# A change to a kernel

A Trainium2 kernel in raw Bass for eight cores. Each change is traced through the code before it is run; then its result is given, and at the end why.

## The inputs

From the reference program:

~~~python
kernel_name = 'mk_vit_tower_cls_d1_tok_img4096_r4_7762e8'
~~~

The reference program's inputs, by name, type and shape, before any split over the cores:

~~~text
x: float32 [32, 128, 64, 2]
cls_tok: float32 [1, 1, 1024]
L0_tok_log_dt: float32 [128, 2]
L0_tok_Lambda: float32 [64, 2]
L0_attn_wq: float32 [1024, 1024]
L0_attn_wk: float32 [256, 1024]
L0_attn_wv: float32 [256, 1024]
L0_attn_wo: float32 [1024, 1024]
L0_ffn_bases: int8 [4, 1024, 1024]
L0_ffn_alphas: float32 [4, 1024, 1]
~~~

## The kernel

This version passes the check below. Parts that the changes do not touch are left out, as marked.

~~~python
import math
from contextlib import ExitStack
import numpy as np
import concourse.bass as bass
from concourse import mybir
F32 = mybir.dt.float32
F32R = mybir.dt.float32r
BF16 = mybir.dt.bfloat16
ALU = mybir.AluOpType
ACT = mybir.ActivationFunctionType
AX = mybir.AxisListType
P = 128
NCORES = 8
BATCH = 32
NB = BATCH // NCORES
T = 128
H = T
D = 1024
NS = 64
IC = D // P
# ... lines 21 to 24 left out
NA, NC, ND = 16, 8, 8
# ... lines 26 to 29 left out
MAGIC = 1.5 * 2.0**23
TURN = 6.283185
# ... lines 32 to 36 left out
PW = 256
# ... lines 38 to 40 left out
HC = 8
STEPS = H // HC
XK = 3
QUARTER = STEPS // 4
CW = 32
def host_constants(core):
# ... lines 47 to 49 left out
    e = np.concatenate([np.arange(ND), ND * np.arange(NC), NBT * ((np.arange(NA) + a_first) % NA)])
# ... lines 51 to 53 left out
    upper = [-TURN, half_pi, -TURN, 0, -1, 1, half_pi, 1, -1, root, EPS_LN]
    lower = [TURN, 0, -TURN, half_pi, 1, -1, half_pi, -1, 1, root, EPS_LN]
    signs = np.array([upper if x else lower for x in top], np.float32)
    c["small"] = np.concatenate([exps, signs], axis=1)
# ... lines 58 to 68 left out
def need(engine, semaphore, value):
    if value > 0:
        engine.wait_ge(semaphore, value)
def quarter_columns(t, blocks, quarter):
    return t[:, blocks, :].rearrange("p i (b q h) -> p i b q h", b=NB, q=4)[:, :, :, quarter, :]
def load_rows(sp, mem, io, steps, dst, loaded):
    for k in range(XK):
        sp.wait_ge(mem["tok_stored"][k], 16 * len(range(k, steps.stop, XK)))
# ... lines 77 to 100 stand in the diff
        dt = sb("dt", [P, 2, H])
        small = sb("small", [P, NSMALL])
        lam, exps, signs = small[:, 0:2], small[:, 2:2 + NE], small[:, 2 + NE:NSMALL]
        eshift = sb("eshift", [P, NE])
        g = sb("g", [P, 5])
        lam2 = sb("lam2", [P, 2])
        a = sb("a", [P, 2, H])
        turns = sb("turns", [P, H])
        z = sb("z", [P, 2, 2, H])
        SZ = {"D": H * ND, "C": H * NC, "A": H * NA}
        OFF = {"D": 0, "C": H * ND, "A": H * (ND + NC)}
        phase = sb("phase", [P, sum(SZ.values())])
# ... lines 113 to 117 left out
        A1 = sb("A1", [P, H * NA])
        early = lambda k, first, n: mem["stage"][k][:, first:first + n]
# ... lines 120 to 127 left out
        w1, w2 = early(1, 12 * H, H * NB), early(0, 0, H * NB)
# ... lines 129 to 135 left out
        whole = work[:].rearrange("p k n -> p (k n)")
        PAIRS = HC // 2
        xk = [(mem["last_tokens"] if i == (STEPS - 1) % XK else sb(f"xk{i}", [P, PAIRS * NBT]))[:, 0:PAIRS * NBT]
              for i in range(XK)]
# ... lines 140 to 155 left out
        bias = sb("p_bias", [P, 1])
        pW = [ctx.enter_context(nc.psum_tensor(f"pW{i}", [P, IC, P], F32)) for i in range(2)]
# ... lines 158 to 160 left out
        pD = ctx.enter_context(nc.psum_tensor("pD", [P, H * ND], F32))
        pU = ctx.enter_context(nc.psum_tensor("pU", [P, 512], F32))
        pG = ctx.enter_context(nc.psum_tensor("pG", [P, 512], F32))
# ... lines 164 to 170 left out
        wf_copied = sem("p_wf_copied")
# ... lines 172 to 179 left out
        turns_ready = sem("p_turns_ready")
        a_phase = sem("p_a_phase")
        a_round = sem("p_a_round")
# ... lines 183 to 185 left out
        a_reduced = sem("p_a_reduced")
        y_sin = sem("p_y_sin")
        half2_ready = sem("p_half2_ready")
        c_sin = sem("p_c_sin")
        d_abs = sem("p_d_abs")
        d_sin = sem("p_d_sin")
        a_abs = sem("p_a_abs")
# ... lines 193 to 199 stand in the diff
        g1_ready = sem("p_g1_ready")
        g2_ready = sem("p_g2_ready")
        g_ready = sem("p_g_ready")
        u_ready = sem("p_u_ready")
        multiplied = sem("p_multiplied")
        evicted = sem("p_evicted")
        tok_stored = mem["tok_stored"]
# ... lines 207 to 211 left out
        var_ready = sem("p_var_ready")
        rstd_ready = sem("p_rstd_ready")
        bias_ready = sem("p_bias_ready")
        rows_ready = sem("p_rows_ready")
# ... lines 216 to 222 stand in the diff
                return mem["ch"][:, i, :], mem["cl"][:, i, :], pX[half][:, 0:4 * CW].rearrange("p (i c) -> p i c", i=4)
            return (quarter_columns(mem["th"], i, t - 1), quarter_columns(mem["tl"], i, t - 1),
                    pX[half].rearrange("p (i h b) -> p i b h", i=4, b=NB))
        tile_rows = lambda t: slice(0, CW) if t == 0 else slice(0, P)
        grid = lambda v, ne: v.rearrange("p (h e) -> p h e", e=ne)
        E0 = {"D": 0, "C": ND, "A": ND + NC}
        NEXP = {"D": ND, "C": NC, "A": NA}
        part = lambda n: phase[:, OFF[n]:OFF[n] + SZ[n]]
        mpart = lambda n: mag[:, OFF[n]:OFF[n] + SZ[n]]
        D2, A2 = part("D"), part("A")
        A_CUTS = 4
        a_cut = lambda t, k: t[:, SZ["A"] // A_CUTS * k:SZ["A"] // A_CUTS * (k + 1)]
        def outer(v, n):
            e0, ne = E0[n], NEXP[n]
            return (v.unsqueeze(2).broadcast_to([P, H, ne]),
                    eshift[:, e0:e0 + ne].unsqueeze(1).broadcast_to([P, H, ne]))
        cut = lambda t, i, n: grid(t[:, i * HC * n:(i + 1) * HC * n], n)
# ... lines 240 to 242 left out
        def g_product(U, A, i):
            return (cut(U, i, NB).unsqueeze(3).broadcast_to([P, HC, NB, NA]),
                    cut(A, i, NA).unsqueeze(2).broadcast_to([P, HC, NB, NA]))
        b_view = lambda t: t.rearrange("p (h c d) -> p h c d", h=HC, c=NC)
        g_view = lambda t: t.rearrange("p (h c a) -> p h c a", h=HC, c=NB)
        @block.sync
        def _(sp):
            sp.dma_start(logdt[:], io["log_dt"].partition_broadcast(P)).then_inc(loaded, 16)
            sp.dma_start(alpha[0][:], io["alphas"]).then_inc(alpha_loaded, 16)
            sp.dma_start(delta[:], io["delta"]).then_inc(alpha_loaded, 16)
            sp.dma_start(w1[:], io["W"]).then_inc(w_loaded, 16)
            for half in range(2):
                there, here = slice(NS * half, NS * half + NS), slice(NS * (1 - half), NS * (1 - half) + NS)
                sp.dma_start(w2[there], io["W"][here]).then_inc(w_loaded, 16)
            def store_weights(p):
                sp.wait_ge(wf_copied, 2 * p + 2)
                sp.dma_start(io["wf"][p], wfs[p % 2][:]).then_inc(wf_stored[p % 2], 16)
            store_weights(0)
            store_weights(1)
# ... lines 262 to 268 stand in the diff
                    sp.wait_ge(wf_stored[q % 2], 32)
                    load_rows(sp, mem, io, steps, rows[q + 1], rows_loaded[q])
                else:
                    sp.wait_ge(turned, 2)
                    load_rows(sp, mem, io, steps if q == 2 else steps[:-1], mem["xn"][q - 2], mem["rows_loaded"][q - 2])
            for i in range(STEPS):
# ... lines 275 to 282 stand in the diff
                    n = PANEL_AFTER.index(i)
                    sp.dma_start(mem["stage"][n][:], io["panels"][n]).then_inc(mem["panel_loaded"][n], 16)
            load_quarter(3)
        @block.gpsimd
        def _(pool):
            G_ = nc.gpsimd
            def load_bases(c):
                need(pool, wf_ready, c - NBASE + 1)
                pool.dma_start(base[c % NBASE][:], io["bases"][:, PER * c:PER * (c + 1)]).then_inc(
                    base_loaded[c % NBASE], 16)
            G_.memset(mem["minus_half"][:], -0.5).then_inc(half_ready, 1)
            for c in range(NBASE):
                load_bases(c)
            pool.wait_ge(half_ready, 1)
            v = alpha_part[:].rearrange("p b r -> p (b r)")
            def make_pick(chunks):
                cols = slice(NPARTS * PER * chunks.start, NPARTS * PER * chunks.stop)
# ... lines 300 to 313 stand in the diff
                pool.wait_ge(c_sin, k + 1)
                G_.tensor_tensor(t[:], t[:], mpart("C"), ALU.mult).then_inc(scaled, 1)
# ... lines 316 to 326 stand in the diff
                    r = tile_rows(t)
                    pool.wait_ge(var_ready, t + 1)
# ... lines 329 to 342 stand in the diff
            act.wait_ge(loaded, 32)
            nc.scalar.activation(dt[:], logdt[:], ACT.Exp).then_inc(dt_ready, 1)
            act.wait_ge(z_ready, 1)
            nc.scalar.activation(tanh, z[:, :, 0, :], ACT.Tanh, scale=0.5).then_inc(tanh_ready, 1)
            act.wait_ge(a_ready, 1)
            def magnitudes(name):
                for e in range(NEXP[name]):
                    last = nc.scalar.activation(grid(mpart(name), NEXP[name])[:, :, e], a[:, 0, :], ACT.Exp,
                                                scale=eshift[:, E0[name] + e:E0[name] + e + 1])
                last.then_inc(mag_ready, 1)
            def copy_weights(n):
                p = n // 2
                act.wait_ge(wf_ready, n + 1)
                if n % 2 == 0:
                    need(act, wf_stored[p % 2], 16 * (p // 2))
                nc.scalar.activation(wfs[p % 2][:, :, P * (n % 2):P * (n % 2) + P], pW[min(n, LATE) % 2 if n < LATE else 1][:],
                                     ACT.Copy).then_inc(wf_copied, 1)
            act.wait_ge(tanh_ready, 1)
            nc.scalar.activation(tanh2, tanh[:, 1], ACT.Square).then_inc(tanh2_ready, 1)
            nc.scalar.activation(root2, tanh[:, 1], ACT.Square, scale=-math.sqrt(EPS_TOK) / 2,
                                 bias=signs[:, 9:10]).then_inc(tanh2_ready, 1)
            magnitudes("D")
            magnitudes("C")
            magnitudes("A")
            act.wait_ge(y_phase, 1)
            nc.scalar.activation(sin_y, phase_y[:], ACT.Sin, scale=TURN).then_inc(y_sin, 1)
            act.wait_ge(y_sin, 1)
# ... lines 370 to 375 stand in the diff
                nc.scalar.activation(t[:], t[:], ACT.Sin, scale=signs[:, 2 * k:2 * k + 1],
                                     bias=signs[:, 2 * k + 1:2 * k + 2]).then_inc(c_sin, 1)
            act.wait_ge(d_abs, 1)
# ... lines 379 to 392 stand in the diff
                act.wait_ge(multiplied, i + 1)
                need(act, tok_stored[i % XK], 16 * (i // XK))
                nc.scalar.activation(xk[i % XK], pK[i % 2], ACT.Copy).then_inc(evicted, 1)
                if i in CHUNK_AFTER:
                    copy_weights(CHUNK_AFTER[i])
                for t in after(i, 0):
# ... lines 399 to 408 left out
                    nc.scalar.activation(shift[r], total[r], ACT.Copy, scale=-1.0 / (32 * D)).then_inc(mean_ready, 1)
                    nc.scalar.activation(mean[r], total[r], ACT.Copy, scale=-1.0 / D).then_inc(mean_ready, 1)
                for t in after(i, SQUARE):
                    r = tile_rows(t)
                    act.wait_ge(mean_ready, 2 * t + 2)
                    nc.scalar.activation(unused[r], (mem["xc"] if t == 0 else rows[t])[r], ACT.Square, scale=1.0 / 32,
                                         bias=shift[r], accum_out=squares[r]).then_inc(squares_ready, 1)
                    act.wait_ge(squares_ready, t + 1)
                    nc.scalar.activation(var[r], squares[r], ACT.Identity, bias=signs[r, 10:11]).then_inc(var_ready, 1)
                for t in after(i, NORM):
                    r = tile_rows(t)
                    act.wait_ge(rstd_ready, t + 1)
                    nc.scalar.activation(bias[r], mean[r], ACT.Copy, scale=rstd[r]).then_inc(bias_ready, 1)
                    act.wait_ge(bias_ready, t + 1)
                    nc.scalar.activation(rows[t][r], (mem["xc"] if t == 0 else rows[t])[r], ACT.Identity, scale=rstd[r],
                                         bias=bias[r]).then_inc(rows_ready, 1)
                for t in after(i, HIGH):
                    for half in range(2):
                        act.wait_ge(turned, 2 * t + half + 1)
                        high, _, source = tile_parts(t, half)
                        nc.scalar.activation(high, source, ACT.Copy).then_inc(high_ready, 1)
                if i in SPLIT_AFTER:
                    k = SPLIT_AFTER.index(i)
# ... lines 432 to 438 stand in the diff
        def _(dve):
            n = [0]
            def link(ins):
                n[0] += 1
                ins.then_inc(chain, 1)
                dve.wait_ge(chain, n[0])
# ... lines 445 to 447 left out
            link(V.tensor_scalar(g[:, 0:1], lam[:, 0:1], 0.0, None, ALU.is_gt))
            for i in range(2):
                V.tensor_scalar(a[:, i, :], dt[:, i, :], lam[:, i:i + 1], None, ALU.mult)
            link(V.tensor_scalar(g[:, 4:5], g[:, 0:1], -2.0, 1.0, ALU.mult, ALU.add))
            link(V.tensor_scalar(z[:, 0], a[:], g[:, 4:5], None, ALU.mult))
# ... lines 453 to 455 left out
            link(V.tensor_scalar(g[:, 3:4], g[:, 0:1], -float(NBT * (NA - 1)), None, ALU.mult))
            for k, name in enumerate("DCA"):
                e = slice(E0[name], E0[name] + NEXP[name])
                last = V.tensor_scalar(eshift[:, e], exps[:, e], g[:, k + 1:k + 2], None, ALU.add)
            last.then_inc(a_ready, 1)
# ... lines 461 to 469 stand in the diff
            for k in range(NPARTS):
                last = V.tensor_copy(alpha_part[:, :, k], alpha[k][:])
                if k + 1 < NPARTS:
# ... lines 473 to 478 stand in the diff
            yv = pU[:].rearrange("p (s r h) -> p s r h", s=2, r=2)
            V.tensor_scalar(yv[:, 0], z[:, :, 1, :], 1.0 / TWO_PI, None, ALU.mult)
            link(V.tensor_scalar(yv[:, 1], z[:, :, 1, :], 0.5 / TWO_PI, None, ALU.mult))
            link(V.tensor_scalar(k_y, pU[:], MAGIC, MAGIC, ALU.add, ALU.subtract))
# ... lines 483 to 501 stand in the diff
            link(V.tensor_tensor(ws, half2, ps, ALU.mult))
            sv = two(sin_y[:, 0:2 * H])
            V.scalar_tensor_tensor(m[:, 1], ps, 0.5, sv, ALU.mult, ALU.mult)
            link(V.tensor_tensor(m[:, 0], tanh, ws, ALU.subtract))
            V.tensor_scalar(xs[:, 0], m[:, 1, 1], lam[:, 1:2], None, ALU.mult)
            link(V.tensor_scalar(xs[:, 1], m[:, 1, 1], lam[:, 0:1], None, ALU.mult))
            vs = ws
            V.scalar_tensor_tensor(vs[:, 0], m[:, 0, 1], lam[:, 0:1], xs[:, 0], ALU.mult, ALU.subtract)
            V.scalar_tensor_tensor(vs[:, 1], m[:, 0, 1], lam[:, 1:2], xs[:, 1], ALU.mult, ALU.add)
            u_den = ps[:, 1]
            link(V.tensor_scalar(u_den, tanh2, -1.0, 1.0, ALU.mult, ALU.add))
            link(V.tensor_tensor(u_den, half2[:, 1], u_den, ALU.mult))
            link(V.tensor_tensor(u_den, u_den, tanh2, ALU.add))
            link(V.scalar_tensor_tensor(den, u_den, lam2[:, 0:1], root2, ALU.mult, ALU.add))
            link(V.tensor_tensor(ps[:, 0], den, qs[:, 0], ALU.mult))
            link(V.reciprocal(inv, ps[:, 0]))
            V.tensor_tensor(qs[:, 1], inv, qs[:, 1], ALU.mult)
            V.tensor_tensor(xs, m[:, :, 0], vs[:, 0:1].broadcast_to([P, 2, H]), ALU.mult)
            link(V.tensor_tensor(cr[:], m[:, :, 0], vs[:, 1:2].broadcast_to([P, 2, H]), ALU.mult))
            V.tensor_tensor(cp[:, 0], xs[:, 0], cr[:, 1], ALU.add)
            link(V.tensor_tensor(cp[:, 1], xs[:, 1], cr[:, 0], ALU.subtract))
            F = ws
            link(V.tensor_tensor(F, cp[:], qs[:, 1:2].broadcast_to([P, 2, H]), ALU.mult))
            per_image = lambda t: t.unsqueeze(2).broadcast_to([P, H, NB])
            wv = lambda t: grid(t, NB)
            dve.wait_ge(w_loaded, 48)
            V.scalar_tensor_tensor(wv(pU[:]), per_image(F[:, 1]), signs[:, 8:9], wv(w1), ALU.mult, ALU.mult)
            link(V.tensor_tensor(wv(ut), wv(w2), per_image(F[:, 0]), ALU.mult))
            link(V.tensor_tensor(U2[:], pU[:], ut, ALU.subtract))
            V.scalar_tensor_tensor(wv(pU[:]), per_image(F[:, 0]), signs[:, 7:8], wv(w1), ALU.mult, ALU.mult)
            link(V.tensor_tensor(wv(ut), wv(w2), per_image(F[:, 1]), ALU.mult))
            V.tensor_tensor(pU[:], pU[:], ut, ALU.subtract).then_inc(u_ready, 1)
            dve.wait_ge(mag_ready, 3)
            dve.wait_ge(d_sin, 1)
            V.tensor_tensor(pD[:], pD[:], mpart("D"), ALU.mult).then_inc(d1_scaled, 1)
# ... lines 537 to 543 stand in the diff
                    high, low, source = tile_parts(t, half)
                    V.tensor_tensor(low, source, high.bitcast(F32), ALU.subtract).then_inc(low_ready, 1)
            for i in range(STEPS):
                if i == LOW_AFTER:
                    low_parts(0)
# ... lines 549 to 565 stand in the diff
            def weights(n):
                pe.wait_ge(pick_ready, 1 if n < 2 else 2)
                pe.wait_ge(base_loaded[n % NBASE], 16 * (n // NBASE + 1))
                need(pe, wf_copied, n - 1 if n < LATE else n)
                for b in range(PER):
                    for i in range(IC):
                        for k in range(NPARTS):
                            last = nc.tensor.matmul(pW[n % 2 if n < LATE else 1][:, i, OB * b:OB * (b + 1)],
                                                    base[n % NBASE][:, b, P * i:P * (i + 1)],
                                                    pick[:, NPARTS * (PER * n + b) + k, :],
                                                    start=(k == 0), stop=(k == NPARTS - 1))
# ... lines 577 to 584 stand in the diff
                pe.wait_ge(b2_ready, i + 1)
                pe.wait_ge(g_ready, i + 1)
                need(pe, evicted, i - 1)
                for q in range(PAIRS):
                    for k, b in enumerate((B1, B2)):
                        for r in range(2):
                            h = 2 * q + r
                            last = nc.tensor.matmul(pK[i % 2][64 * r:64 * r + NB * NA, q * NBT:(q + 1) * NBT],
                                                    G[u][:, h * NB * NA:(h + 1) * NB * NA],
                                                    b[u][:, h * NBT:(h + 1) * NBT], start=(k == 0), stop=(k == 1))
                last.then_inc(multiplied, 1)
                if i in CHUNK_AFTER:
                    weights(CHUNK_AFTER[i])
# ... lines 598 to 603 stand in the diff
                        r = tile_rows(t)
                        wide = r.stop
                        for k in range(4):
# ... lines 607 to 609 left out
                        last.then_inc(turned, 1)
# ... lines 611 to 616 left out
ITEMS = ("x", "cv", "cvt", "ck", "ckt", "v", "k", "q", "a", "o", "oc", "y", "f", "fc")
def schedule():
    x = lambda tile: [("x", tile, 0), ("x", tile, 1)]
    y = lambda tile: [("y", tile, 0), ("y", tile, 1)]
    s = [("ns", 2), ("n", 2), ("ns", 3), ("cv",), ("n", 3)] + x(2) + [("kp", 0)] + x(3) + [("kp", 1)]
# ... lines 622 to 640 left out
    for u in range(UNITS + 1):
        for j in range(4):
            if u >= 1:
                s += [("t", u - 1, j)]
            quarter = 4 * u + j - 1
            if 0 <= quarter < 4 * UNITS:
                s += [("ex", quarter // 4, quarter % 4)]
# ... lines 648 to 667 left out
    bank, before, latest, turn = {}, {}, {}, 0
# ... lines 669 to 677 left out
def place_of(panel):
    return panel % RING if panel < F_PANEL else RING if panel == F_PANEL else (panel - 1) % RING
def panel_of(step):
    kind = step[0]
    first = {"cv": V_PANEL, "v": V_PANEL, "ck": K_PANEL, "k": K_PANEL, "q": Q_PANEL, "o": O_PANEL, "f": F_PANEL, "fc": F_PANEL}
# ... lines 683 to 689 stand in the diff
        if step[0] in ITEMS:
            ITEM[step] = len(ITEM)
    LAST_USE = {}
    for step, number in ITEM.items():
# ... lines 694 to 699 left out
    with ExitStack() as ctx:
        sb = lambda n, s, d=F32: ctx.enter_context(nc.sbuf_tensor(n, s, d))
        sem = lambda n: ctx.enter_context(nc.semaphore(n))
        stage, panel_loaded = mem["stage"], mem["panel_loaded"]
# ... lines 704 to 718 left out
        with ExitStack() as early:
            QT = early.enter_context(nc.sbuf_tensor("QT", [P, IC, ROWS], F32))
# ... lines 721 to 725 left out
        V = sb("V", [P, NB, KVW // HD, VE])
# ... lines 727 to 739 left out
        pI = [ctx.enter_context(nc.psum_tensor(f"pI{i}", [P, ROWS], F32)) for i in range(2)]
        pS = [ctx.enter_context(nc.psum_tensor(f"pS{j}", [P, 4 * T], F32)) for j in range(2)]
        pT = [ctx.enter_context(nc.psum_tensor(f"pT{j}", [P, 4 * T], F32)) for j in range(2)]
        pO = [ctx.enter_context(nc.psum_tensor(f"pO{k}", [P, 4 * T], F32)) for k in range(2)]
        item_banks = pI + pT + pS
        outputs = [t[:, 0:8 * VE].rearrange("p (m i e) -> p m i e", i=2, e=VE) for t in pO]
        const_loaded = mem["const_loaded"]
        x_loaded = sem("x_loaded")
        chain = sem("vector_chain")
        var_ready = sem("var_ready")
# ... lines 750 to 755 left out
        split_high, split_low = mem["split_high"], mem["split_low"]
# ... lines 757 to 765 left out
        zeros_ready = sem("zeros_ready")
        exped = sem("exped")
        ecls_ready = sem("ecls_ready")
        pt_ready = sem("pt_ready")
        pt_copied = sem("pt_copied")
# ... lines 771 to 777 stand in the diff
        def parts_of(step):
            kind = step[0]
            if kind == "a":
                b, kb = UNIT[step[1]]
# ... lines 782 to 798 left out
        @block.sync
        def _(sp):
            load_rows(sp, mem, io, range(STEPS - 1, STEPS), xn[1], mem["rows_loaded"][1])
            for n in range(2, PANELS):
                sp.wait_ge(split_low, n - 1)
                need(sp, sum_ready, min(n - 2, F_PANEL - 1) - O_PANEL + 1)
                src = io["panels"][n] if n < F_PANEL else io["wf"][n - F_PANEL].rearrange("p i n -> p (i n)")
                sp.dma_start(stage[n % 2][:], src).then_inc(panel_loaded[n % 2], 16)
                if n == K_PANEL + 3:
                    for b in range(NB):
                        sp.dma_start(x[:, b, :], io["x_tok"][:, b, :]).then_inc(x_loaded, 16)
            stores = 0
            for step in SEQ:
                if step[0] == "f":
                    sp.wait_ge(item_taken, ITEM[step] + 1)
                    _, p, b = step
                    sp.dma_start(io["out"][b, :, panel_cols(p)], x[:, b, panel_cols(p)]).then_inc(stored, 16)
                    stores += 1
                elif step[0] == "fc":
                    sp.wait_ge(item_taken, ITEM[step] + 1)
                    sp.dma_start(io["out_cls"], xc[0:CW, 0:P]).then_inc(stored, 16)
                    stores += 1
            sp.wait_ge(stored, 16 * stores)
        def norm_rows(kind, tile):
            return slice(0, CW) if (kind, tile) == ("m", CLS) else slice(0, P)
# ... lines 824 to 829 stand in the diff
            for step in SEQ:
                kind = step[0]
                if kind in STATS:
                    i = NORMS[STATS[kind], step[1]]
                    rows = norm_rows(STATS[kind], step[1])
                    pool.wait_ge(var_ready, i + 1)
                    nc.gpsimd.tensor_tensor(rstd[i % 2][rows, :], mv[i % 2][rows, 1:2], minus_half[rows, :],
                                            ALU.pow).then_inc(rstd_ready, 1)
                if kind == "low" and step[1] not in VECTOR_SPLITS:
                    n = step[1]
                    pool.wait_ge(split_high, n + 1)
                    if n - 1 in VECTOR_SPLITS:
                        pool.wait_ge(split_low, n)
                    nc.gpsimd.tensor_tensor(wl[place_of(n)].rearrange("p i n -> p (i n)"), stage[n % 2][:],
                                            wh[place_of(n)].rearrange("p i n -> p (i n)").bitcast(F32),
                                            ALU.subtract).then_inc(split_low, 1)
                elif kind == "sums":
# ... lines 847 to 851 left out
                    of_head = stage[n % 2][:].rearrange("p (k m n) -> p k m n", k=2, m=GROUPS)
                    for m in range(1, GROUPS):
# ... lines 854 to 856 left out
                        nc.gpsimd.tensor_tensor(out, of_head[:, :, 0] if m == 1 else out, of_head[:, :, m],
                                                ALU.add).then_inc(done, 1)
                elif kind in ("k", "q"):
# ... lines 860 to 869 left out
                    nc.gpsimd.tensor_tensor(out, rc[r % 2][:], rs[r % 2][:],
                                            ALU.add if kind == "q" else ALU.subtract).then_inc(roped, 1)
        @block.scalar
        def _(act):
            for step in SEQ:
                kind = step[0]
                if kind == "split":
# ... lines 877 to 883 left out
                    nc.scalar.activation(wh[place_of(n)].rearrange("p i n -> p (i n)"), stage[n % 2][:],
                                         ACT.Copy).then_inc(split_high, 1)
# ... lines 886 to 888 left out
                elif kind == "a":
                    kb = UNIT[step[1]][1]
                    act.wait_ge(item_ready, ITEM[step] + 1)
                    nc.scalar.activation(parts_of(step)[0], source_of(step), ACT.Identity,
                                         bias=vcol[:, kb:kb + 1]).then_inc(high_ready, 1)
                elif kind == "ex":
# ... lines 895 to 897 left out
                    for m in range(4):
                        v = quarter_of(pr[par], j)[:, m, :]
                        last = nc.scalar.activation(v, v, ACT.Exp, scale=-1.0, bias=top[par][:, 4 * m + j:4 * m + j + 1])
# ... lines 901 to 909 left out
        @block.vector
        def _(dve):
            V_ = nc.vector
            n = [0]
            def link(ins):
                n[0] += 1
                ins.then_inc(chain, 1)
                dve.wait_ge(chain, n[0])
            def statistics(step):
# ... lines 919 to 928 left out
                link(last)
                need(dve, xn_ready, i - 1)
                link(V_.bn_aggr(mv[i % 2][rows, :], stats[i % 2][rows]))
                V_.tensor_scalar(mv[i % 2][rows, 1:2], mv[i % 2][rows, 1:2], EPS_LN, None, ALU.add).then_inc(var_ready, 1)
            def norm(step):
# ... lines 934 to 941 left out
                V_.tensor_scalar(xn[i % 2][rows, :], src[rows], mv[i % 2][rows, 0:1], rstd[i % 2][rows, :], ALU.subtract,
                                 ALU.mult).then_inc(xn_ready, 1)
            def rotary(step):
# ... lines 945 to 951 left out
                if step[0] == "k":
                    dve.wait_ge(item_taken, number + 1)
                    V_.tensor_scalar(rc[r % 2][:], rc[r % 2][:], kcls[:, step[1]:step[1] + 1], -1.0,
                                     ALU.subtract, ALU.mult).then_inc(key_ready, 1)
            for step in SEQ:
# ... lines 957 to 960 left out
                    statistics(step)
                elif kind in ("n", "m"):
                    norm(step)
# ... lines 964 to 969 stand in the diff
                                     wh[place_of(panel)].rearrange("p i n -> p (i n)").bitcast(F32),
                                     ALU.subtract).then_inc(split_low, 1)
                elif kind in ("x", "y", "a"):
# ... lines 973 to 975 left out
                    if kind == "a":
                        kb = UNIT[step[1]][1]
                        V_.scalar_tensor_tensor(lo, src, vcol[:, kb:kb + 1], hi.bitcast(F32), ALU.add,
                                                ALU.subtract).then_inc(item_taken, 1)
                    else:
                        V_.tensor_tensor(lo, src, hi.bitcast(F32), ALU.subtract).then_inc(item_taken, 1)
                elif kind == "sc":
# ... lines 983 to 988 left out
                    V_.tensor_tensor(v, four(pS[j % 2]), mask[:].unsqueeze(1).broadcast_to([P, 4, T]),
                                     ALU.add).then_inc(masked, 1)
# ... lines 991 to 993 left out
                elif kind == "on":
# ... lines 995 to 999 left out
                    link(V_.tensor_tensor(of_bank(sums), outputs[k][:, :, :, HD], of_bank(ecls), ALU.add))
                    link(V_.reciprocal(of_bank(rec), of_bank(sums)))
# ... lines 1002 to 1006 left out
                elif number is not None:
                    dve.wait_ge(item_ready, number + 1)
                    if kind in ("cv", "ck"):
                        dve.wait_ge(mem["tok_stored"][(STEPS - 1) % XK], 16 * len(range((STEPS - 1) % XK, STEPS, XK)))
                        V_.tensor_copy((vrow if kind == "cv" else krow)[:], bank[:, 0:KVW]).then_inc(item_taken, 1)
# ... lines 1012 to 1019 left out
                    elif kind == "v":
                        dve.wait_ge(item_taken, ITEM["cv",] + 1)
                        by_head = lambda t: t.rearrange("p (h d) -> p h d", d=HD)
                        V_.tensor_tensor(V[:, step[1], :, 0:HD], by_head(bank[:, 0:KVW]), by_head(vrow[:]),
                                         ALU.subtract).then_inc(item_taken, 1)
                    elif kind in ("k", "q"):
                        rotary(step)
                    elif kind in ("o", "f"):
# ... lines 1028 to 1031 left out
                        V_.tensor_tensor(res, bank[:, 0:PW], res, ALU.add).then_inc(item_taken, 1)
                    else:
# ... lines 1034 to 1036 left out
                        V_.tensor_tensor(res, bank[0:CW, 0:width], res, ALU.add).then_inc(item_taken, 1)
        @block.tensor
        def _(pe):
            pe.wait_ge(const_loaded, 48)
# ... lines 1041 to 1047 left out
            C = (ch, cl)
            def key_part(block, quarters):
                W = (wh[place_of(K_PANEL)], wl[place_of(K_PANEL)])
                out = item_banks[BANK["k", block]][:].rearrange("p (b q h) -> p b q h", b=NB, q=4)[:, :, quarters, :]
                rows = [t[:].rearrange("p i (b q h) -> p i b q h", b=NB, q=4)[:, :, :, quarters, :] for t in X]
                c = slice(P * block, P * block + P)
                return three(out, lambda k, i: W[k][:, i, c], lambda k, i: rows[k][:, i])
            def item(step):
# ... lines 1056 to 1059 left out
                panel = panel_of(step)
                if panel is not None:
                    pe.wait_ge(split_low, panel + 1)
                    W = (wh[place_of(panel)], wl[place_of(panel)])
# ... lines 1064 to 1071 left out
                                                   xn[NORMS[norm] % 2][0:rows, c:c + P], ident[0:rows, 0:rows])
                elif kind == "a":
                    u = step[1]
                    pe.wait_ge(on_done, 2 * u + 2)
# ... lines 1076 to 1081 stand in the diff
                    row = vrow if kind == "cvt" else krow
                    for kb in range(2):
                        last = nc.tensor.transpose(bank[:, P * kb:P * (kb + 1)], row[:, P * kb:P * (kb + 1)], ident[:])
                elif kind == "v":
# ... lines 1086 to 1108 left out
            for step in SEQ:
                kind = step[0]
                if kind in ITEMS:
# ... lines 1112 to 1117 stand in the diff
                    if j % 2 == 1:
                        continue
                    b, kb = UNIT[u]
                    if j == 0:
# ... lines 1122 to 1149 left out
def build(nc, io):
    with ExitStack() as ctx:
        io["x_tok"] = nc.dram_tensor("x_tok", [H, NB, D], F32, kind="Internal").ap()
        io["wf"] = nc.dram_tensor("wf", [D // PW, P, IC, PW], F32, kind="Internal").ap()
        mem = {"stage": [ctx.enter_context(nc.sbuf_tensor(f"stage{i}", [P, IC * PW], F32)) for i in range(2)],
               "panel_loaded": [ctx.enter_context(nc.semaphore(f"panel_loaded{i}")) for i in range(2)]}
        for name, shape in (("xc", [P, D]), ("ident", [P, P]), ("mask", [P, T]), ("rope", [P, 2 * T]), ("minus_half", [P, 1])):
            mem[name] = ctx.enter_context(nc.sbuf_tensor(name, shape, F32))
        with ExitStack() as early:
            mem["mag"] = early.enter_context(nc.sbuf_tensor("mag", [P, 2 * IC * PW], F32))
            mem["base"] = [early.enter_context(nc.sbuf_tensor(f"base{i}", [P, IC * ROWS], BF16)) for i in range(4)]
        for name, shape in (("w0", [P, 2, IC, PW]), ("th", [P, IC, ROWS]), ("tl", [P, IC, ROWS]), ("w1", [P, 2, IC, PW]),
                            ("ch", [P, IC, CW]), ("cl", [P, IC, CW])):
            mem[name] = ctx.enter_context(nc.sbuf_tensor(name, shape, F32R))
        mem["last_tokens"] = ctx.enter_context(nc.sbuf_tensor("last_tokens", [P, HC * NBT], F32))
        mem["xn"] = [ctx.enter_context(nc.sbuf_tensor(f"xn{i}", [P, D], F32)) for i in range(2)]
        for name in ("const_loaded", "xc_loaded", "split_high", "split_low"):
# ... lines 1167 to 1174 stand in the diff
    from concourse.bass_utils import run_bass_kernel_spmd
    lay = np.ascontiguousarray
    f = lambda a: np.asarray(a)
    heads = lambda w: w.reshape(2, 4, GROUPS, HD, -1).transpose(0, 2, 1, 3, 4).reshape(D, -1)
# ... lines 1179 to 1199 left out
    io = {}
    for name, a in cores[0].items():
        io[name] = nc.dram_tensor("in_" + name, a.shape, mybir.dt.from_np(a.dtype), kind="ExternalInput").ap()
    io["out"] = nc.dram_tensor("out_tokens", (NB, T, D), F32, kind="ExternalOutput").ap()
    io["out_cls"] = nc.dram_tensor("out_cls", (CW, P), F32, kind="ExternalOutput").ap()
    build(nc, io)
# ... lines 1206 to 1211 left out
~~~

## The check

Each version is built for the chip and then run in the instruction-level simulator with its race detector on. The run must end, and the outputs must be finite and agree with the reference within bounds. A version can fail by a data race, a semaphore race, a deadlock, NaN or inf, wrong values, a read of memory that it has not written, or a refusal by the build. The simulator fills memory that was never written with NaN and refuses most reads of bytes that still belong to an earlier tile.

## Change 1, to the kernel above

~~~diff
--- before.py
+++ after.py
@@ -77,24 +77,25 @@
     first, count = steps.start % QUARTER * HC * NB, len(steps) * HC * NB
     src = io["x_tok"][steps.start * HC:steps.stop * HC].rearrange("h b n -> (h b) n")
     sp.dma_start(dst[first:first + count, :], src).then_inc(loaded, 16)
-def prelude(nc, mem, io):
+def prelude(nc, mem, io, block, scope):
     CHUNKS = D // P
     PER = P // OB
     NBASE = 4
     DEEP = 3
-    LATE = 6
-    START = (0, 2 * QUARTER - 1, 3 * QUARTER - 1)
+    LATE = 5
+    START = (2, 2 * QUARTER - 1, 3 * QUARTER - 1)
     SQUARE, NORM, TURN_ROWS, HIGH, RSTD = 1, 2, 4, 5, 5
-    LOW_AFTER = 9
+    LOW_AFTER = 11
     after = lambda i, lag: [t for t, first in enumerate(START) if min(first + lag, STEPS - 1) == i]
     before = lambda i, lag: [t for t, first in enumerate(START) if min(first + lag, STEPS) == i]
-    PANEL_AFTER = (2, 6)
-    SPLIT_AFTER = (6, 10)
-    CHUNK_AFTER = {0: LATE, 2: LATE + 1}
-    STORE_AFTER = 3
+    PANEL_AFTER = (0, 2)
+    SPLIT_AFTER = (9, 11)
+    CHUNK_AFTER = {0: LATE, 1: LATE + 1, 3: LATE + 2}
+    STORE_AFTER = {1: 2, 5: 3}
+    A_QUARTERS = {1: 1, 4: 2, 7: 3}
     with ExitStack() as ctx:
         sb = lambda n, s, d=F32: ctx.enter_context(nc.sbuf_tensor(n, s, d))
-        sem = lambda n: ctx.enter_context(nc.semaphore(n))
+        sem = lambda n: scope.enter_context(nc.semaphore(n))
         NE = ND + NC + NA
         NSMALL = 2 + NE + 11
         logdt = sb("logdt", [P, 2, H])
@@ -193,7 +194,8 @@
         a_sin = sem("p_a_sin")
         d1_scaled = sem("p_d1_scaled")
         scaled = sem("p_scaled")
-        a_scaled = sem("p_a_scaled")
+        a1_scaled = sem("p_a1_scaled")
+        a2_scaled = sem("p_a2_scaled")
         chain = sem("p_vector_chain")
         b1_ready = sem("p_b1_ready")
         b2_ready = sem("p_b2_ready")
@@ -216,7 +218,7 @@
         turned = sem("p_turned")
         high_ready = sem("p_high_ready")
         low_ready = sem("p_low_ready")
-        block = ctx.enter_context(nc.Block())
+        mem["tokens_multiplied"], mem["tokens_evicted"], mem["early_low"] = multiplied, evicted, low_ready
         def tile_parts(t, half):
             i = slice(4 * half, 4 * half + 4)
             if t == 0:
@@ -262,7 +264,6 @@
             for name in ("ident", "mask", "rope"):
                 sp.dma_start(mem[name][:], io[name]).then_inc(mem["const_loaded"], 16)
             sp.dma_start(mem["xc"][:], io["cls"].partition_broadcast(P)).then_inc(mem["xc_loaded"], 16)
-            store_weights(2)
             def load_quarter(q):
                 steps = range(QUARTER * q, QUARTER * (q + 1))
                 if q < 2:
@@ -275,8 +276,8 @@
                 sp.wait_ge(evicted, i + 1)
                 dst = io["x_tok"][i * HC:(i + 1) * HC].rearrange("(q r) b (a p) -> (r b a) q p", r=2, p=NBT)
                 sp.dma_start(dst, xk[i % XK].rearrange("r (q p) -> r q p", p=NBT)).then_inc(tok_stored[i % XK], 16)
-                if i == STORE_AFTER:
-                    store_weights(3)
+                if i in STORE_AFTER:
+                    store_weights(STORE_AFTER[i])
                 if i % QUARTER == 0 and i > 0:
                     load_quarter(i // QUARTER - 1)
                 if i in PANEL_AFTER:
@@ -300,14 +301,14 @@
                 shape = [P, cols.stop - cols.start, OB]
                 G_.tensor_tensor(pick[:, cols], deltab[:].unsqueeze(1).broadcast_to(shape),
                                  v[:, cols].unsqueeze(2).broadcast_to(shape), ALU.mult).then_inc(pick_ready, 1)
+            pool.wait_ge(turns_ready, 1)
+            G_.tensor_tensor(grid(A2, NA), *outer(turns[:], "A"), ALU.mult).then_inc(a_phase, 1)
+            pool.wait_ge(a_round, 1)
+            G_.tensor_tensor(A2, A2, whole[:, 0:SZ["A"]], ALU.subtract).then_inc(a_reduced, 1)
             pool.wait_ge(parts_ready, 1)
             make_pick(range(0, 2))
             make_pick(range(2, CHUNKS))
-            pool.wait_ge(turns_ready, 1)
-            G_.tensor_tensor(grid(A2, NA), *outer(turns[:], "A"), ALU.mult).then_inc(a_phase, 1)
             load_bases(NBASE)
-            pool.wait_ge(a_round, 1)
-            G_.tensor_tensor(A2, A2, whole[:, 0:SZ["A"]], ALU.subtract).then_inc(a_reduced, 1)
             load_bases(NBASE + 1)
             pool.wait_ge(mag_ready, 1)
             for k, t in enumerate((C1, C2)):
@@ -316,11 +317,12 @@
                 load_bases(NBASE + 2 + k)
             pool.wait_ge(d_sin, 2)
             G_.tensor_tensor(D2, D2, mpart("D"), ALU.mult).then_inc(scaled, 1)
-            for t in range(2):
-                pool.wait_ge(a_sin, t + 1)
-                G_.tensor_tensor((A1[:], A2)[t], (A1[:], A2)[t], mpart("A"), ALU.mult).then_inc(a_scaled, 1)
+            def scale_a2(quarter):
+                v = a_cut(A2, quarter)
+                G_.tensor_tensor(v, v, a_cut(mpart("A"), quarter), ALU.mult).then_inc(a2_scaled, 1)
+            pool.wait_ge(a_sin, 2)
+            scale_a2(0)
             pool.wait_ge(scaled, 3)
-            pool.wait_ge(a_scaled, 2)
             pool.wait_ge(u_ready, 1)
             def norm_parts(i):
                 for t in before(i, RSTD):
@@ -329,14 +331,21 @@
                     G_.tensor_tensor(rstd[r], var[r], mem["minus_half"][r], ALU.pow).then_inc(rstd_ready, 1)
             for i in range(STEPS):
                 norm_parts(i)
+                if i in A_QUARTERS:
+                    scale_a2(A_QUARTERS[i])
                 need(pool, multiplied, i - DEEP + 1)
+                if i % (STEPS // A_CUTS) == 0:
+                    pool.wait_ge(a2_scaled, i // (STEPS // A_CUTS) + 1)
                 G_.tensor_tensor(b_view(B2[i % DEEP]), *b_product(C2, D2, i), ALU.mult).then_inc(b2_ready, 1)
                 G_.tensor_tensor(g_view(G2[i % DEEP]), *g_product(U2, A2, i), ALU.mult).then_inc(g2_ready, 1)
             norm_parts(STEPS)
-            pool.wait_ge(mem["split_high"], 2)
-            G_.tensor_tensor(mem["w1"][:, 1].rearrange("p i n -> p (i n)"), mem["stage"][1][:],
-                             mem["w1"][:, 0].rearrange("p i n -> p (i n)").bitcast(F32),
-                             ALU.subtract).then_inc(mem["split_low"], 1)
+            for k in range(2):
+                pool.wait_ge(mem["split_high"], k + 1)
+                if k == 1:
+                    pool.wait_ge(mem["split_low"], 1)
+                G_.tensor_tensor(mem[f"w{k}"][:, 1].rearrange("p i n -> p (i n)"), mem["stage"][k][:],
+                                 mem[f"w{k}"][:, 0].rearrange("p i n -> p (i n)").bitcast(F32),
+                                 ALU.subtract).then_inc(mem["split_low"], 1)
         @block.scalar
         def _(act):
             act.dma_start(small[:], io["small"]).then_inc(loaded, 16)
@@ -370,6 +379,8 @@
             nc.scalar.activation(half2, two(sin_y[:, 2 * H:4 * H]), ACT.Square).then_inc(half2_ready, 1)
             act.wait_ge(d_phase, 1)
             nc.scalar.activation(D1a[:], D2, ACT.Abs).then_inc(d_abs, 1)
+            act.wait_ge(a_reduced, 1)
+            nc.scalar.activation(A1[:], A2, ACT.Abs).then_inc(a_abs, 1)
             copy_weights(0)
             act.wait_ge(c_phase, 2)
             for k, t in enumerate((C1, C2)):
@@ -379,14 +390,11 @@
             nc.scalar.activation(pD[:], D1a[:], ACT.Sin, scale=-TURN, bias=signs[:, 6:7]).then_inc(d_sin, 1)
             nc.scalar.activation(D2, D2, ACT.Sin, scale=TURN).then_inc(d_sin, 1)
             copy_weights(1)
-            act.wait_ge(a_reduced, 1)
-            nc.scalar.activation(A1[:], A2, ACT.Abs).then_inc(a_abs, 1)
             act.wait_ge(a_abs, 1)
+            nc.scalar.activation(A1[:], A1[:], ACT.Sin, scale=-TURN, bias=signs[:, 6:7]).then_inc(a_sin, 1)
             copy_weights(2)
-            nc.scalar.activation(A1[:], A1[:], ACT.Sin, scale=-TURN, bias=signs[:, 6:7]).then_inc(a_sin, 1)
-            copy_weights(3)
             nc.scalar.activation(A2, A2, ACT.Sin, scale=TURN).then_inc(a_sin, 1)
-            for n in range(4, LATE):
+            for n in range(3, LATE):
                 copy_weights(n)
             n_var = [0]
             for i in range(STEPS):
@@ -432,7 +440,8 @@
                     act.wait_ge(mem["panel_loaded"][k], 16)
                     if k == 0:
                         act.wait_ge(scaled, 3)
-                        act.wait_ge(a_scaled, 2)
+                        act.wait_ge(a1_scaled, A_CUTS)
+                        act.wait_ge(a2_scaled, A_CUTS)
                     nc.scalar.activation(mem[f"w{k}"][:, 0].rearrange("p i n -> p (i n)"), mem["stage"][k][:],
                                          ACT.Copy).then_inc(mem["split_high"], 1)
         @block.vector
@@ -461,9 +470,11 @@
             dve.wait_ge(a_ready, 1)
             V.tensor_scalar(turns[:], a[:, 1, :], 1.0 / TWO_PI, None, ALU.mult).then_inc(turns_ready, 1)
             turns_p = pG[:, 0:H]
+            V.tensor_tensor(lam2[:, 0:1], lam[:, 0:1], lam[:, 0:1], ALU.mult)
+            V.tensor_tensor(lam2[:, 1:2], lam[:, 1:2], lam[:, 1:2], ALU.mult)
             link(V.tensor_scalar(turns_p, a[:, 1, :], 1.0 / TWO_PI, None, ALU.mult))
-            k_d, k_y, k_c = whole[:, 2048:3072], whole[:, 3072:3584], whole[:, 3584:4608]
-            k_a = whole[:, 0:SZ["A"]]
+            V.tensor_tensor(lam2[:, 0:1], lam2[:, 0:1], lam2[:, 1:2], ALU.add)
+            k_d, k_y = whole[:, 2048:3072], whole[:, 3072:3584]
             link(V.tensor_tensor(grid(pD[:], ND), *outer(turns_p, "D"), ALU.mult))
             dve.wait_ge(alpha_loaded, 32)
             V.tensor_copy(deltab[:], delta[:])
@@ -473,6 +484,8 @@
                     link(last)
                     link(V.tensor_tensor(alpha[k + 1][:], alpha[k][:], alpha_part[:, :, k], ALU.subtract))
             last.then_inc(parts_ready, 1)
+            dve.wait_ge(a_phase, 1)
+            V.tensor_scalar(whole[:, 0:SZ["A"]], A2, MAGIC, MAGIC, ALU.add, ALU.subtract).then_inc(a_round, 1)
             link(V.tensor_scalar(k_d, pD[:], MAGIC, MAGIC, ALU.add, ALU.subtract))
             V.tensor_tensor(D2, pD[:], k_d, ALU.subtract).then_inc(d_phase, 1)
             dve.wait_ge(z_ready, 1)
@@ -483,19 +496,17 @@
             V.tensor_tensor(phase_y[:], pU[:], k_y, ALU.subtract).then_inc(y_phase, 1)
             f_c = part("C")
             link(V.tensor_tensor(grid(f_c, NC), *outer(turns_p, "C"), ALU.mult))
-            link(V.tensor_scalar(k_c, f_c, MAGIC, MAGIC, ALU.add, ALU.subtract))
-            link(V.tensor_tensor(f_c, f_c, k_c, ALU.subtract))
+            halves = [f_c[:, 512 * k:512 * k + 512] for k in range(2)]
+            V.tensor_scalar(pU[:], halves[0], MAGIC, MAGIC, ALU.add, ALU.subtract)
+            link(V.tensor_scalar(pG[:], halves[1], MAGIC, MAGIC, ALU.add, ALU.subtract))
+            V.tensor_tensor(halves[0], halves[0], pU[:], ALU.subtract)
+            link(V.tensor_tensor(halves[1], halves[1], pG[:], ALU.subtract))
             for k, t in enumerate((C1, C2)):
                 V.scalar_tensor_tensor(t[:], f_c, signs[:, 4 + k:5 + k], f_c, ALU.mult, ALU.max).then_inc(c_phase, 1)
-            dve.wait_ge(a_phase, 1)
-            V.tensor_scalar(k_a, A2, MAGIC, MAGIC, ALU.add, ALU.subtract).then_inc(a_round, 1)
             ps = two(pU[:, 0:2 * H])
             qs = two(pU[:, 2 * H:4 * H])
             ws, xs = two(pG[:, 0:2 * H]), two(pG[:, 2 * H:4 * H])
             dve.wait_ge(tanh2_ready, 2)
-            V.tensor_tensor(lam2[:, 0:1], lam[:, 0:1], lam[:, 0:1], ALU.mult)
-            link(V.tensor_tensor(lam2[:, 1:2], lam[:, 1:2], lam[:, 1:2], ALU.mult))
-            V.tensor_tensor(lam2[:, 0:1], lam2[:, 0:1], lam2[:, 1:2], ALU.add)
             V.tensor_scalar(ps, tanh, 1.0, None, ALU.add)
             link(V.tensor_scalar(qs, tanh, -1.0, 1.0, ALU.mult, ALU.add))
             dve.wait_ge(half2_ready, 1)
@@ -537,7 +548,11 @@
             dve.wait_ge(u_ready, 1)
             dve.wait_ge(d1_scaled, 1)
             dve.wait_ge(scaled, 3)
-            dve.wait_ge(a_scaled, 1)
+            def scale_a1(quarter):
+                v = a_cut(A1[:], quarter)
+                V.tensor_tensor(v, v, a_cut(mpart("A"), quarter), ALU.mult).then_inc(a1_scaled, 1)
+            dve.wait_ge(a_sin, 1)
+            scale_a1(0)
             def low_parts(t):
                 for half in range(2):
                     dve.wait_ge(high_ready, 2 * t + half + 1)
@@ -549,17 +564,16 @@
                 u = i % DEEP
                 need(dve, multiplied, i - DEEP + 1)
                 need(dve, g_ready, i)
+                if i in A_QUARTERS:
+                    scale_a1(A_QUARTERS[i])
+                if i % (STEPS // A_CUTS) == 0:
+                    dve.wait_ge(a1_scaled, i // (STEPS // A_CUTS) + 1)
                 V.tensor_tensor(g_view(pG[:]), *g_product(pU[:], A1, i), ALU.mult).then_inc(g1_ready, 1)
                 V.tensor_tensor(b_view(B1[u]), *b_product(C1, pD, i), ALU.mult).then_inc(b1_ready, 1)
                 dve.wait_ge(g1_ready, i + 1)
                 dve.wait_ge(g2_ready, i + 1)
                 V.tensor_tensor(G[u], pG[:], G2[u], ALU.add).then_inc(g_ready, 1)
             low_parts(1)
-            dve.wait_ge(var_ready, len(START))
-            dve.wait_ge(mem["split_high"], 1)
-            V.tensor_tensor(mem["w0"][:, 1].rearrange("p i n -> p (i n)"), mem["stage"][0][:],
-                            mem["w0"][:, 0].rearrange("p i n -> p (i n)").bitcast(F32),
-                            ALU.subtract).then_inc(mem["split_low"], 1)
             low_parts(2)
         @block.tensor
         def _(pe):
@@ -577,8 +591,7 @@
                 last.then_inc(wf_ready, 1)
             for n in range(LATE):
                 weights(n)
-            pe.wait_ge(mem["const_loaded"], 48)
-            pe.wait_ge(wf_copied, LATE - 1)
+            pe.wait_ge(wf_copied, LATE)
             for i in range(STEPS):
                 u = i % DEEP
                 pe.wait_ge(b1_ready, i + 1)
@@ -598,6 +611,7 @@
                 for t in after(i, TURN_ROWS):
                     pe.wait_ge(rows_ready, t + 1)
                     if t == 0:
+                        pe.wait_ge(mem["const_loaded"], 48)
                         pe.wait_ge(wf_copied, CHUNKS)
                     for half in range(2):
                         need(pe, low_ready, 2 * (t - 1) + half + 1)
@@ -683,7 +697,7 @@
     if kind not in first:
         return None
     return first[kind] + (step[1] // 2 if kind == "q" else step[1] if kind in ("o", "f") else 0)
-def transformer(nc, mem, io):
+def transformer(nc, mem, io, block):
     SEQ = schedule()
     ITEM = {}
     for step in SEQ:
@@ -771,7 +785,6 @@
         pv_done = sem("pv_done")
         on_done = sem("on_done")
         stored = sem("stored")
-        block = ctx.enter_context(nc.Block())
         tile_cols = lambda b: slice(T * b, T * (b + 1))
         panel_cols = lambda p: slice(PW * p, PW * (p + 1))
         four = lambda bank: bank[:].rearrange("p (i t) -> p i t", i=4)
@@ -824,6 +837,8 @@
         @block.gpsimd
         def _(pool):
             pool.wait_ge(const_loaded, 48)
+            for k in range(XK):
+                pool.wait_ge(mem["tok_stored"][k], 16 * len(range(k, STEPS, XK)))
             nc.gpsimd.memset(V[:, :, :, HD:VE], 1.0).then_inc(ones_ready, 1)
             for t in pr:
                 nc.gpsimd.memset(t[:].rearrange("p (n k) -> p n k", k=TZ)[:, :, T:TZ], 0.0).then_inc(zeros_ready, 1)
@@ -964,6 +979,8 @@
                 elif kind == "low" and step[1] in VECTOR_SPLITS:
                     panel = step[1]
                     dve.wait_ge(split_high, panel + 1)
+                    if panel == 2:
+                        dve.wait_ge(split_low, 2)
                     if panel - 1 not in VECTOR_SPLITS:
                         dve.wait_ge(split_low, panel)
                     V_.tensor_tensor(wl[place_of(panel)].rearrange("p i n -> p (i n)"), stage[panel % 2][:],
@@ -1076,6 +1093,9 @@
                     for i in range(4):
                         last = nc.tensor.transpose(bank[:, i * T:(i + 1) * T], ob[u % 2][:, i * T:(i + 1) * T], ident[:])
                 elif kind in ("cv", "ck"):
+                    if kind == "cv":
+                        pe.wait_ge(mem["early_low"], 2)
+                        pe.wait_ge(mem["tokens_evicted"], STEPS)
                     last = three(bank[:, 0:KVW], lambda k, i: C[k][:, i, 0:1].broadcast_to([P, P]), lambda k, i: W[k][:, i, :])
                 elif kind in ("cvt", "ckt"):
                     pe.wait_ge(item_taken, ITEM[kind[:2],] + 1)
@@ -1112,6 +1132,7 @@
                     item(step)
                 elif kind == "kp":
                     pe.wait_ge(split_low, K_PANEL + 1)
+                    pe.wait_ge(mem["early_low"], 6)
                     key_part(step[1], KEY_PARTS[0])
                 elif kind == "sc":
                     _, u, j = step
@@ -1167,8 +1188,9 @@
             mem[name] = ctx.enter_context(nc.semaphore(name))
         mem["tok_stored"] = [ctx.enter_context(nc.semaphore(f"tok_stored{i}")) for i in range(XK)]
         mem["rows_loaded"] = [ctx.enter_context(nc.semaphore(f"rows_loaded{i}")) for i in range(2)]
-        prelude(nc, mem, io)
-        transformer(nc, mem, io)
+        block = ctx.enter_context(nc.Block())
+        prelude(nc, mem, io, block, ctx)
+        transformer(nc, mem, io, block)
 def kernel(x, cls_tok, L0_tok_log_dt, L0_tok_Lambda, L0_attn_wq, L0_attn_wk, L0_attn_wv, L0_attn_wo,
            L0_ffn_bases, L0_ffn_alphas):
     import concourse.bacc as bacc
~~~

### Trace

1. The diff, in order.
 - `prelude` takes `block, scope`. Its semaphores live in `scope`; its SBUF and PSUM tensors still end with `ctx`.
 - LATE 6→5, START[0] 0→2, LOW_AFTER 9→11, and new PANEL/SPLIT/CHUNK/STORE tables.
 - `a_scaled` becomes `a1_scaled` and `a2_scaled`, each in four quarters.
 - SP issues weight stores 2 and 3 inside the loop.
 - Pool runs the A phase before the picks, scales A2 by quarter, and makes both early low splits.
 - ACT moves `Abs` of A and the weight copies.
 - DVE moves lam2 and a_round, rounds C through pU and pG, scales A1 by quarter, and loses the w0 split.
 - PE waits `wf_copied, LATE`; its const wait moves.
 - The transformer shares the block, with waits on tok_stored, split_low, early_low and tokens_evicted.

2. Weight chunks. STEPS=16, QUARTER=4. Chunks 0..4 use pW[0,1,0,1,0]; chunks 5, 6, 7 use pW[1] after steps 0, 1, 3. `need(pe, wf_copied, n - 1 if n < LATE else n)` gives 5 for chunk 5, so chunk 3 has left pW[1]; chunk 6 needs 6, copied in ACT step 0; chunk 7 needs 7, from ACT step 1. `pe.wait_ge(wf_copied, LATE)` is 5, so chunk 4 has left pW[0] before the loop. ACT copies 0, 1, 2, then `range(3, LATE)` gives 3, 4. All eight appear once.

3. Can the stores stall? `STORE_AFTER = {1: 2, 5: 3}`. Store 2 waits wf_copied 6 (ACT step 0) and store 3 waits 8 (ACT step 3). `load_quarter(0)` at step 4 waits wf_stored[0]≥32, supplied by stores 0 and 2; `load_quarter(1)` at step 8 gets stores 1 and 3. `copy_weights(6)` needs wf_stored[1]≥16, from store 1. No cycle.

4. The A phase. DVE raises turns_ready, then later waits a_phase after parts_ready. Pool raises a_phase from turns_ready alone and waits a_round next. Pool's picks come after a_reduced, but DVE has raised parts_ready before a_round, so no loop forms. ACT waits a_reduced before copy 0, and neither producer needs copy 0 by then. Bases 6 and 7 need wf_ready 3 and 4, thus wf_copied 1 and 2, which ACT gives with copies 0 and 1. Closed. Where alpha_part lies is left out.

5. DVE's C rounding. pU was last read by the unlinked `phase_y` subtraction; the linked `grid(f_c, NC)` op stands between, so its wait follows that read on the in-order queue. pG holds turns_p, last read by that same linked op. Each new subtraction takes one PSUM input and one SBUF input, which is legal. The first subtraction is followed by a linked second, so the `scalar_tensor_tensor` readers see both halves. The two lam2 products precede the linked turns_p op, and the add precedes a linked pD op. Closed.

6. Quarters. A has 2048 elements, 512 a quarter, 128 a step, so quarter k serves steps 4k..4k+3. Quarters are scaled at steps 1, 4, 7 and waited for at 4 (≥2), 8 (≥3) and 12 (≥4). Step 0 waits for 1. Both engines scale in place after a_sin (1 for A1, 2 for A2) and wait before use. Closed.

7. mag shares bytes with w0: `early` frees 16 KiB of mag and w0 is 16 KiB. A's magnitudes lie at floats 2048..4095, which is w0[:,1]. ACT's w0[:,0] split at step 9 waits a1_scaled 4 and a2_scaled 4, both issued at step 7. Pool writes w0[:,1] after split_high 1, hence after those reads. DVE's removed wait on var_ready 3 suggests that ACT's `unused` output may lie there too. Pool has `norm_parts(STEPS)`, which waits var_ready 3, before its split, so that wait has a successor. Could `unused` clobber magnitudes? Its definition is left out. START[0]=2 puts tile 0's first ACT work after multiplied 3, when quarters 0 and 1 are finished; 1024 floats at the front of w0[:,1] would be exactly those two. Not decided by a printed line, but no fault shown.

8. Norm chain. Tile 0: square at 3, rstd in pool before step 7, norm at ACT 4. Pool reaches 7 once step 6 is issued, needing multiplied 4; ACT 4 already holds multiplied 5. Tile 1: rstd before 12 needs multiplied 9, with norm at 9. Tile 2: rstd after 15 needs 13, with norm at 13. PE turns at 6, 11, 15; high at 7, 12, 15. PE's turn 1 waits low_ready 1, 2 from DVE's step 11, which waits high_ready 2 from ACT 7. Turn 2 waits low_ready 3, 4, after DVE's loop. No cycle.

9. Panels load after evicted 1 and 3, so DVE has finished w1 and w2 (u_ready precedes step 0). Other early stage views are left out. Pool issues split_low 1, then 2; DVE's panel 2 now waits for 2, so the order of increments holds.

10. The joint block removes a barrier between phases. For PSUM, if the tensors are placed in order, pI takes pW[0], pS takes pW[1], pT takes pD, and pO takes pU and pG. `cv` waits tokens_evicted 16, which frees pK and, through multiplied 16, pD, pU and pG. pX is last read by high and low of tile 2; `kp` waits early_low 6 before later banks. Before `kp` stand only cv and two x items. Bank assignment is left out, but three items in turn through `pI + pT + pS` do not reach pS.

11. SBUF over the old scope. ACT's split of panel 2 needs that panel's load. SP issues it after `load_rows`, which waits for every tok_stored, and ACT itself waited turned 6. DVE begins after low_parts(2), hence after turned 6 and all products. Its first statistics could overlap in time the DRAM stores of xk from steps 13 and 14. Tile 3's rows cover those stores; tile 2's do not. Only stats and mv are exposed, at unprinted addresses.

12. Pool's memsets of V and pr wait all tok_stored. That covers the xk reads and every product. PE's last transposes of rows[2] need not be finished by then: nothing printed makes pool wait turned 6. Whether V or pr covers rows[2] depends on left-out allocations, so this is a possible race, not a shown one.

13. Weighing. The counts and cycles close. The riskiest new access is pool's `memset(V...)` without the old barrier; its added loop over `tok_stored` orders it after token multiplication and storage, leaving only the tile 2 transposes to placement. The waits at cv, kp and panel 2 match the remaining hazards. The forecast is a pass, with a data race from that placement as the main alternative.

Verdict before the run: it passes the check (chance of passing: 62 in 100).

### Result

The version failed with a data race.

~~~text
RaceCondition: Single-core race (core 0)
WRITE(pr0) without proper synchronization with prior op READ(wfs1) which is PE instruction #1041, but this WRITE is only synchronized with PE instructions through #1040.
Prior Instruction I-1783 :  PE Matmult wait:S[p_low_ready]>=3 out=[dt.float32@pW1_set:[[1024, 128], [1, 128]]] in=[dt.float32@ident_set:[[128, 128], [1, 128]], dt.float32@wfs1_set:[[2048, 128], [1, 128]]] start_tensor_calc=True stop_tensor_calc=True is_transpose=True tile_size=(128, 128) tile_position=(0, 0) 
Current Instruction I-1874 :  PL Memset out=[dt.float32@pr0_set+128:[[2064, 128], [129, 16]]] mode=Const constant=0  update:S[zeros_ready]++1
~~~

## Trying a fix

Step 12 found it: the memset of `pr0` overlaps `wfs1`, still read by PE #1041, tile 2's first transposes (`p_low_ready>=3`). Pool needs `early_low` 6. The DVE has step 11's gap, likely harmless: `statistics` never awaits `tok_stored` itself, so it gets those waits.

~~~diff
--- before.py
+++ after.py
@@ -840,4 +840,5 @@
             for k in range(XK):
                 pool.wait_ge(mem["tok_stored"][k], 16 * len(range(k, STEPS, XK)))
+            pool.wait_ge(mem["early_low"], 6)
             nc.gpsimd.memset(V[:, :, :, HD:VE], 1.0).then_inc(ones_ready, 1)
             for t in pr:
@@ -931,4 +932,6 @@
                 ins.then_inc(chain, 1)
                 dve.wait_ge(chain, n[0])
+            for k in range(XK):
+                dve.wait_ge(mem["tok_stored"][k], 16 * len(range(k, STEPS, XK)))
             def statistics(step):
                 kind, tile = STATS[step[0]], step[1]
~~~

`low_ready` 6 follows `high_ready` 6, which follows `turned` 6, so every tile 2 transpose is done before Pool's memsets. Pool has already issued its last `rstd` and both early splits, and SP's token stores need nothing from the later DVE code, so neither wait closes a cycle. The remaining risk is another overlap between the two scopes at an unprinted address, which this early race may have hidden. Chance of passing: 79 in 100.

The patched version passed the check.

The run confirms that no race is left in the check; the patched version was not run on a chip. The Pool wait cures the fault but orders more than needed: "`early_low` 6" also waits for the DVE's low parts, where exporting `turned` and waiting for 6 would order the reported read before the memset. "`statistics` never awaits" guesses at left-out lines. The DVE waits were not tested alone.

## Why change 1 failed

The rule, that engines run independently and unsynchronised access to the same memory is a hazard, is the Trainium skill's (Architecture — The Big Picture). Before the change each phase had its own `nc.Block()`, and the boundary between the two kept the old phase's reads ahead of the reused bytes' first writes. A chip would be harmed if the memset landed first: zeros could enter the rows before they are transposed. No run shows it.

The trace in hindsight. Step 12 reached the exact gap: "nothing printed makes pool wait turned 6". It then called this "a possible race, not a shown one", and step 13 left "only the tile 2 transposes to placement" yet forecast a pass. The missing order was certain from the print; only the overlap of `pr` with the rows depended on placement. The diff gave evidence on placement: it adds the `tok_stored` waits directly before Pool's memsets of `V` and `pr`, which suggests that these tensors reuse prelude bytes, and PE's step-15 transposes come after `last.then_inc(multiplied, 1)`. That should have put the data race first.

Step 11 is true as far as it goes. It lets the DVE's first statistics overlap the xk stores and leaves this open "at unprinted addresses". The patched version adds DVE waits there, but no run shows a race at that place, so their need is not proven.

To carry over. When two phases that share reused SBUF bytes lose the barrier between them, list the last accesses to those bytes by each engine and DMA in the old phase, and check that the first write of the new phase to the same bytes is ordered after all of them. A wait for stored products does not cover transposes issued after them on the same engine.
